# A change to a kernel

A Trainium2 kernel in raw Bass. Each change is traced through the code before it is run; then its result is given, and at the end why.

## The inputs

From the reference program:

~~~python
kernel_name = 'mk_macaron_d2_jaxref_r8_98ced8'
~~~

The reference program's inputs, by name, type and shape:

~~~text
L0_attn_x: float32 [2, 1024, 128]
L0_attn_W_attn: float32 [128, 384]
L0_attn_b_attn: float32 [384]
L0_attn_W_proj: float32 [128, 128]
L0_attn_b_proj: float32 [128]
L0_ffn_gate_w: float32 [8, 128]
L0_ffn_gate_bias: float32 [8]
L0_ffn_w1: float32 [8, 256, 128]
L0_ffn_w2: float32 [8, 128, 256]
L0_ffn_w3: float32 [8, 256, 128]
L0_ffn_sw1: float32 [256, 128]
L0_ffn_sw2: float32 [128, 256]
L0_ffn_sw3: float32 [256, 128]
L1_attn_Wq: float32 [128, 128]
L1_attn_bq: float32 [128]
L1_attn_Wk: float32 [128, 128]
L1_attn_bk: float32 [128]
L1_attn_Wv: float32 [128, 128]
L1_attn_bv: float32 [128]
L1_attn_Wo: float32 [128, 128]
L1_attn_bo: float32 [128]
L1_attn_rel_bias: float32 [32, 16]
L1_attn_W1: float32 [128, 128]
L1_attn_b1: float32 [128]
L1_attn_W2: float32 [128, 128]
L1_attn_b2: float32 [128]
L1_ffn_attn_norm_w: float32 [128]
L1_ffn_ffn_norm_w: float32 [128]
L1_ffn_qkv_w: float32 [128, 1536]
L1_ffn_qkv_b: float32 [1536]
L1_ffn_proj_w: float32 [1024, 128]
L1_ffn_proj_b: float32 [128]
L1_ffn_attn_sink: float32 [16]
L1_ffn_gate_w: float32 [128, 32]
L1_ffn_gate_b: float32 [32]
L1_ffn_W_up: float32 [32, 128, 256]
L1_ffn_W_down: float32 [32, 128, 128]
~~~

## The kernel

This version passes the check below. Parts that the changes do not touch are left out, as marked.

~~~python
import numpy as np
import concourse.bass as bass
from concourse import mybir
from contextlib import ExitStack
F32 = mybir.dt.float32
F32R = mybir.dt.float32r
BF16 = mybir.dt.bfloat16
U32 = mybir.dt.uint32
ACT = mybir.ActivationFunctionType
ALU = mybir.AluOpType
AX = mybir.AxisListType.X
D = 128
B, L = 2, 1024
T = B * L
NC = 512
NCH = T // NC
# ... lines 17 to 19 left out
def chunk(n, width=NC):
    return slice(n * width, (n + 1) * width)
class Phase:
# ... lines 23 to 25 left out
    def __enter__(self):
        self.stack, self.semaphores = ExitStack(), []
        return self
    def __exit__(self, *what):
        self.stack.__exit__(*what)
# ... lines 31 to 36 left out
    def sb(self, name, shape, dt=F32):
        return self.stack.enter_context(self.nc.sbuf_tensor(f"{self.tag}_{name}", shape, dt))
    def ps(self, name, shape=(128, NC), dt=F32):
        return self.stack.enter_context(self.nc.psum_tensor(f"{self.tag}_{name}", list(shape), dt))
    def sem(self, name):
        self.semaphores.append(self.nc.alloc_semaphore(f"{self.tag}_{name}"))
        return self.semaphores[-1]
    def block(self):
        return self.stack.enter_context(self.nc.Block())
# ... lines 46 to 61 left out
        block = p.block()
        @block.sync
        def _(sp):
            for name in sbuf:
                if name in dram:
                    sp.dma_start(sbuf[name][:], dram[name]).then_inc(loaded, 16)
            sp.wait_ge(loaded, 16 * sum(name in dram for name in sbuf))
        @block.gpsimd
        def _(pool):
            pool.memset(sbuf["zero_bf"][:], 0.0).then_inc(zeroed, 1)
            pool.memset(sbuf["mean_w"][:], 1.0 / D).then_inc(zeroed, 1)
            pool.wait_ge(zeroed, 2)
def feature_norm(nc, tag, sbuf, src, dst, eps, center=True, weight=None, second=None,
                 early=None):
    with Phase(nc, tag) as p:
        mean = [p.ps(f"mean{n}") for n in range(3)] if center else None
        power = p.ps("power", [128, NT])
        spread = [p.ps(f"spread{n}") for n in range(NCH)]
# ... lines 80 to 95 left out
        block = p.block()
        x = dst if center else src
        per_chunk = NC // 128
        @block.sync
        def _(sp):
            if early is not None:
                early.load(sp)
        def lay(engine, n, columns, columns_done, into, done):
            engine.wait_ge(columns_done, 1)
            engine.tensor_tensor(
                into[:, chunk(n)].rearrange("p (t c) -> p t c", c=128),
                sbuf["ident"][:].unsqueeze(1).to_broadcast([128, per_chunk, 128]),
                columns[:, chunk(n, per_chunk)].unsqueeze(2).to_broadcast([128, per_chunk, 128]),
                ALU.mult).then_inc(done[n % 2], 1)
        @block.gpsimd
        def _(pool):
            pool.memset(eps_col[:], eps / D ** 2).then_inc(eps_set, 1)
            for n in range(1, NCH, 2):
                lay(pool, n, inv, inv_done, diagonal, diagonals)
            for n in range(1, NCH if second is not None else 0, 2):
                lay(pool, n, inv2, inv2_done, diagonal2, diagonals2)
        @block.tensor
        def _(pe):
            if center:
                for n in range(NCH):
# ... lines 121 to 130 left out
            for n in range(NCH):
# ... lines 132 to 134 left out
            for n in range(NCH if second is not None else 0):
# ... lines 136 to 141 left out
        def _(act):
            for n in range(NCH):
                if center:
                    act.wait_ge(centered, n + 1)
                act.activation(square[:, chunk(n)], x[:, chunk(n)], ACT.Square).then_inc(squared, 1)
            act.wait_ge(eps_set, 1)
            act.wait_ge(power_done, 1)
            act.activation(dev[:], power[:], ACT.Sqrt, bias=eps_col[:, 0:1],
                           scale=1.0 / D ** 2).then_inc(dev_done, 1)
            if second is not None:
                act.wait_ge(column, 2)
                act.activation(dev[:], inv2[:], ACT.Sqrt, bias=eps_col[:, 0:1],
                               scale=1.0 / D ** 4).then_inc(dev2_done, 1)
        @block.vector
        def _(dve):
            if center:
                for n in range(NCH):
# ... lines 159 to 168 left out
            for n in range(0, NCH, 2):
                lay(dve, n, inv, inv_done, diagonal, diagonals)
            if second is not None:
# ... lines 172 to 176 left out
                for n in range(0, NCH, 2):
                    lay(dve, n, inv2, inv2_done, diagonal2, diagonals2)
            if center:
                dve.wait_ge(centered, NCH)
            for n in range(NCH):
# ... lines 182 to 197 left out
            dve.wait_ge(scaled, NCH)
def router(nc, tag, sbuf, h, cut_h, gate, bias, combine_dram, E, K, softmax_first):
    with Phase(nc, tag) as p:
        logits = p.ps("logits", [128, NT, E])
        turned = [p.ps(f"turned{n}") for n in range(NCH)]
# ... lines 203 to 214 left out
        block = p.block()
# ... lines 216 to 220 left out
        def _(pe):
            for t in range(NT):
                mm = pe.matmul(logits[:, t, :], h[:, chunk(t, 128)], gate[:, 0:E], start=True, stop=True)
            mm.then_inc(logits_done, 1)
            pe.wait_ge(combine_done, 1)
            for t in range(NT):
                mm = pe.transpose(turned[t // 4][0:E, chunk(t % 4, 128)], combine[:, t, :],
                                  sbuf["ident"][:])
                if t % 4 == 3:
                    mm.then_inc(turned_done, 1)
        @block.scalar
        def _(act):
            for n in range(NCH):
                act.activation(cut_h[0][:, chunk(n)], h[:, chunk(n)], ACT.Copy).then_inc(high_done, 1)
            act.wait_ge(shifted, 1)
            if softmax_first:
                act.activation(scores[:], biased[:], ACT.Exp).then_inc(exp_done, 1)
            else:
                act.activation(picked[:, :, 0:K], top[:, :, 0:K], ACT.Exp).then_inc(exp_done, 1)
            for n in range(NCH):
                act.wait_ge(turned_done, n + 1)
                act.activation(combine_T[:, chunk(n)], turned[n][0:E, :], ACT.Copy).then_inc(copied, 1)
# ... lines 243 to 290 left out
        def _(pool):
            pool.memset(ones[:], 1.0).then_inc(ones_set, 1)
            pool.wait_ge(ones_set, 1)
            for n in range(NCH):
                pool.wait_ge(high_done, n + 1)
                pool.tensor_tensor(cut_h[1][:, chunk(n)], h[:, chunk(n)], cut_h[0][:, chunk(n)],
                                   ALU.subtract).then_inc(low_done, 1)
            pool.wait_ge(low_done, NCH)
        @block.sync
        def _(sp):
            if softmax_first:
                sp.wait_ge(ones_set, 1)
                sp.dma_start(combine_dram[E:E + 1, :], ones[:]).then_inc(stored, 16)
            sp.wait_ge(copied, NCH)
            sp.dma_start(combine_dram[0:E, :], combine_T[:]).then_inc(stored, 16)
            sp.wait_ge(stored, 32 if softmax_first else 16)
def cut_parts(phase):
    return phase.sb("h_high", [128, T], F32R), phase.sb("h_low", [128, T], F32R)
def experts(nc, tag, sbuf, cut_h, x, weights, combine_dram, halves, routed, shared, inner=None):
    steps = NCH * halves
# ... lines 311 to 315 left out
    with Phase(nc, tag) as p:
        y = [p.ps(f"y{n}") for n in range(NCH)]
        gate_up = [p.ps(f"gate_up{s}", [128, 2, NC]) for s in range(2)]
# ... lines 319 to 326 left out
        gated = [p.sb(f"gated{s}", [128, NC]) for s in range(SLOTS)]
        hidden = [p.sb(f"hidden{s}", [128, NC]) for s in range(SLOTS)]
        high = [p.sb(f"high{s}", [128, NC], F32R) for s in range(SLOTS)]
        low = [p.sb(f"low{s}", [128, NC], F32R) for s in range(SLOTS)]
# ... lines 331 to 340 left out
        block = p.block()
# ... lines 342 to 405 left out
        def _(pe):
            pe.sem_inc(down_done, EXPERT_CREDIT)
            for n in range(NCH):
                pe.matmul(y[n][:], sbuf["zero_bf"][:, 0:128], sbuf["zero_bf"][:, :], start=True,
                          stop=False, skip_group_check=True)
            def up(it, j):
                slot, n, half = place(j % (2 * steps))
# ... lines 413 to 415 left out
                for which in range(2):
                    at = slice(half * 256 + which * 128, half * 256 + which * 128 + 128)
                    for part, (a, b) in enumerate([(w_high, h_high), (w_high, h_low), (w_low, h_high)]):
                        mm = pe.matmul(gate_up[j % 2][:, which, :], a[slot][:, at], b[:, chunk(n)],
                                       start=(part == 0), stop=(part == 2))
                mm.then_inc(gate_up_done, 1)
            def down(it, j):
                slot, n, half = place(j)
                if j % steps == 0:
                    pe.wait_ge(down_low_done, it * 2 + slot + 1 + 2)
                if j % BY_POOL == BY_POOL - 1:
                    pe.wait_ge(low_done[1], it * (2 * steps // BY_POOL) + (j + 1) // BY_POOL)
                else:
                    pe.wait_ge(low_done[0], it * (2 * steps - 2 * steps // BY_POOL) + j + 1 - j // BY_POOL)
                for a, b in [(down_high, high), (down_low, high), (down_high, low)]:
                    mm = pe.matmul(y[n][:], a[slot][:, chunk(half, 128)], b[j % SLOTS][:], start=False,
                                   stop=False, skip_group_check=True)
                mm.then_inc(down_done, 1)
            for j in range(LEAD):
                up(0, j)
            left = steps if shared else 2 * steps
            def step(it, j, following):
                if not (isinstance(it, int) and j + LEAD >= left):
                    up(it, j + LEAD)
                down(it, j)
            pair_steps(pe, step)
        @block.scalar
        def _(act):
            def silu(it, j):
                act.wait_ge(gate_up_done, it * (2 * steps) + j + 1)
                act.activation(gated[j % SLOTS][:], gate_up[j % 2][:, 0, :], ACT.Silu
                               ).then_inc(silu_done, 1)
            def cut_weights(loaded, k, slot):
                act.wait_ge(w_loaded[slot], loaded * 16)
                act.activation(w_high[slot][:], w[slot][:], ACT.Copy).then_inc(w_high_done, 1)
            def cut_down(loaded, k, slot):
                act.wait_ge(down_loaded[slot], loaded * 16)
                act.wait_ge(down_done, k * steps - steps + EXPERT_CREDIT)
                act.activation(down_high[slot][:], w_down[slot][:], ACT.Copy).then_inc(down_high_done, 1)
            def step(it, j, following):
                if not (isinstance(it, int) and j + 1 == left):
                    silu(it, j + 1)
                act.wait_ge(hidden_done, it * (2 * steps) + j + 1 + EXPERT_CREDIT)
                act.activation(high[j % SLOTS][:], hidden[j % SLOTS][:], ACT.Copy).then_inc(high_done, 1)
                at = (it + 1 + j // steps, following, (j // steps + 1) % 2)
                if following is not None and j % steps == CUT_AT:
                    cut_weights(*at)
                if following is not None and j % steps == CUT_DOWN_AT:
                    cut_down(*at)
            left = steps if shared else 2 * steps
            cut_weights(1, 0, 0)
            cut_down(1, 0, 0)
            silu(0, 0)
            pair_steps(act, step)
        @block.vector
        def _(dve):
            dve.sem_inc(product_done, STEP_CREDIT)
            dve.sem_inc(hidden_done, EXPERT_CREDIT)
            if inner is not None:
                dve.scalar_tensor_tensor(out=x[:], in0=inner[:], scalar=0.5, in1=x[:], op0=ALU.mult,
                                         op1=ALU.add).then_inc(inner_added, 1)
            def step(it, j, following):
                slot, n, half = place(j)
                s = j % SLOTS
                dve.wait_ge(silu_done, it * (2 * steps) + j + 1)
                dve.tensor_tensor(hidden[s][:], gate_up[j % 2][:, 1, :], gated[s][:],
                                  ALU.mult).then_inc(product_done, 1)
                if j % BY_POOL:
                    cut_hidden(dve, it, j - 1)
                if j % steps == 0:
                    dve.wait_ge(share_loaded[slot], it * 16 + 16)
                dve.wait_ge(product_done, it * (2 * steps) + j + 1 + STEP_CREDIT)
                dve.tensor_tensor(hidden[s][:], hidden[s][:], share[slot][:, chunk(n)],
                                  ALU.mult).then_inc(hidden_done, 1)
            pair_steps(dve, step)
            if inner is not None:
                dve.wait_ge(inner_added, 1)
            dve.wait_ge(down_done, total * steps + EXPERT_CREDIT)
            for n in range(NCH):
                dve.scalar_tensor_tensor(out=x[:, chunk(n)], in0=y[n][:], scalar=0.5,
                                         in1=x[:, chunk(n)], op0=ALU.mult,
                                         op1=ALU.add).then_inc(x_done, 1)
            dve.wait_ge(x_done, NCH)
HEADS, KV, DH = 16, 4, 64
# ... lines 500 to 506 stand in the diff
        v_acc = [p.ps(f"v_acc{s}", [128, KV * DH]) for s in range(2)]
        w, cos, sin = early["win_qkv_w"], early["win_cos"], early["win_sin"]
        bias, v_bias = early["win_qk_b"], early["win_v_b"]
        w_high = [p.sb(f"w_high{s}", [128, 256], F32R) for s in range(W_SLOTS)]
        w_low = [p.sb(f"w_low{s}", [128, 256], F32R) for s in range(W_SLOTS)]
        h_high, h_low = p.sb("h_high", [128, T], F32R), p.sb("h_low", [128, T], F32R)
# ... lines 513 to 518 stand in the diff
                                                 p.sem("rotated"))
        v_done, v_copied = p.sem("v_done"), p.sem("v_copied")
        block = p.block()
# ... lines 522 to 528 stand in the diff
            for t in range(NT):
                if t >= 2:
                    pe.wait_ge(v_copied, t - 1)
                pe.matmul(v_acc[t % 2][:], h[:, chunk(t, 128)], w[:, V_AT:], start=True,
                          stop=True).then_inc(v_done, 1)
            pe.wait_ge(h_low_done, NCH)
            for i, (m, n) in enumerate(items):
                if n == 0:
                    pe.wait_ge(w_low_done, m + 1)
                if i >= ROT:
                    pe.wait_ge(sin_done, i - ROT + 1)
                for which in range(2):
                    for part, (a, b) in enumerate([(w_high, h_high), (w_high, h_low), (w_low, h_high)]):
                        mm = pe.matmul(acc[i % ROT][:, which, :], a[m % W_SLOTS][:, chunk(which, 128)],
                                       b[:, chunk(n)], start=(part == 0), stop=(part == 2))
                mm.then_inc(acc_done, 1)
        @block.scalar
        def _(act):
            for n in range(NCH):
                act.activation(h_high[:, chunk(n)], h[:, chunk(n)], ACT.Copy).then_inc(h_high_done, 1)
            early.wait(act)
            for m in range(BLOCKS):
                if m >= W_SLOTS:
                    act.wait_ge(acc_done, (m - W_SLOTS + 1) * NCH)
                act.activation(w_high[m % W_SLOTS][:], w[:, chunk(m, 256)], ACT.Copy
                               ).then_inc(w_high_done, 1)
        @block.vector
        def _(dve):
            def cut(m):
                dve.wait_ge(w_high_done, m + 1)
                dve.tensor_tensor(w_low[m % W_SLOTS][:], w[:, chunk(m, 256)], w_high[m % W_SLOTS][:],
                                  ALU.subtract).then_inc(w_low_done, 1)
            for n in range(NCH):
                dve.wait_ge(h_high_done, n + 1)
                dve.tensor_tensor(h_low[:, chunk(n)], h[:, chunk(n)], h_high[:, chunk(n)],
                                  ALU.subtract).then_inc(h_low_done, 1)
            early.wait(dve)
            for t in range(NT):
                dve.wait_ge(v_done, t + 1)
                dve.tensor_tensor(v[:, t + 1, :], v_acc[t % 2][:], v_bias[:], ALU.add).then_inc(v_copied, 1)
                if t >= NT - W_SLOTS:
                    cut(t - (NT - W_SLOTS))
            for i, (m, n) in enumerate(items):
                if i >= 4:
                    dve.wait_ge(rotated, i - 3)
                dve.wait_ge(acc_done, i + 1)
                pairs = [(by_cos, cos, cos_done), (by_sin, sin, sin_done)]
                for which, (into, factor, done) in enumerate(pairs):
                    dve.scalar_tensor_tensor(out=into[i % 4][:], in0=acc[i % ROT][:, which, :],
                                             scalar=bias[:, which, m:m + 1], in1=factor[:, chunk(n % 2)],
                                             op0=ALU.add, op1=ALU.mult).then_inc(done, 1)
                if n == 1 and W_SLOTS <= m + W_SLOTS - 1 < BLOCKS:
                    cut(m + W_SLOTS - 1)
            dve.wait_ge(v_copied, NT)
        @block.gpsimd
        def _(pool):
            pool.memset(k[:, :, 0:128], 0.0).then_inc(zeroed, 1)
            pool.memset(v[:, 0, :], 0.0).then_inc(zeroed, 1)
            for i in range(len(items)):
                pool.wait_ge(cos_done, i + 1)
                pool.wait_ge(sin_done, i + 1)
                pool.tensor_tensor(target(i), by_cos[i % 4][:], by_sin[i % 4][:], ALU.add
                                   ).then_inc(rotated, 1)
            pool.wait_ge(rotated, len(items))
            pool.wait_ge(zeroed, 2)
HEAD_ORDER = [0, 2, 1, 3]
def window_attention(nc, tag, sbuf, dram, q, k, v, spare):
    UNITS = NT * KV
    scale = DH ** -0.5
    with Phase(nc, tag) as p:
        scores = [p.ps(f"scores{s}", [128, REP, 256]) for s in range(2)]
        turned = p.ps("turned", [128, 2, REP * 128])
        outs = [p.ps(f"outs{s}") for s in range(2)]
        mask = p.sb("mask", [128, 2, 256], BF16)
        mask_f = p.sb("mask_f", [128, 2, 256])
        ident_bf = p.sb("ident_bf", [128, 128], BF16)
        sink = p.sb("sink", [128, 2, HEADS])
        probs = [p.sb(f"probs{s}", [128, REP, 256])[:] for s in range(2)]
        probs += [spare[:, s * 1024:(s + 1) * 1024].rearrange("p (r c) -> p r c", r=REP) for s in range(2)]
        probs_T = [p.sb(f"probs_T{s}", [128, 2, REP * 128]) for s in range(4)]
# ... lines 609 to 619 left out
        block = p.block()
        @block.sync
        def _(sp):
            sp.dma_start(mask_f[:], dram["win_mask"]).then_inc(loaded, 16)
            sp.dma_start(sink[:, 0, :], dram["win_sink"]).then_inc(loaded, 16)
        @block.tensor
        def _(pe):
            pe.wait_ge(masked, 2)
            def score(u):
                t, j = u // KV, u % KV
# ... lines 630 to 652 left out
            def out(pair, kt):
# ... lines 654 to 659 left out
                for e in range(2):
                    mm = pe.matmul(outs[pair % 2][64 * e:64 * e + 64, :],
                                   v[:, t + kt, (j + e) * DH:(j + e + 1) * DH],
# ... lines 663 to 676 left out
        def _(dve):
# ... lines 678 to 686 left out
            def with_sink(u):
                j, s = u % KV, u % 4
# ... lines 689 to 692 left out
            def less_maximum(u):
                j, s = u % KV, u % 4
# ... lines 695 to 732 left out
        def _(act):
# ... lines 734 to 747 left out
            def copy_out(pair):
                t, half = pair // 2, pair % 2
                act.wait_ge(out_done, pair + 1)
                act.activation(q[:, 4 * half:4 * half + 4, chunk(t, 128)],
# ... lines 752 to 763 left out
def project(nc, tag, pieces, early, name, resid, out, load=False):
    count = len(pieces)
    with Phase(nc, tag) as p:
        acc = [p.ps(f"acc{n}") for n in range(NCH)]
        w, b = early[name + "_w"], early[name + "_b"]
        acc_done, added = p.sem("acc_done"), p.sem("added")
        block = p.block()
        @block.sync
        def _(sp):
            if load:
                early.load(sp)
        @block.tensor
        def _(pe):
            early.wait(pe)
            for n in range(NCH):
                for c in range(count):
                    mm = pe.matmul(acc[n][:], w[:, c, :], pieces[c][:, chunk(n)], start=(c == 0),
                                   stop=(c == count - 1))
                mm.then_inc(acc_done, 1)
        @block.vector
        def _(dve):
            early.wait(dve)
            for n in range(NCH):
                dve.wait_ge(acc_done, n + 1)
                dve.scalar_tensor_tensor(out=out[:, chunk(n)], in0=acc[n][:], scalar=b[:, 0:1],
                                         in1=resid[:, chunk(n)], op0=ALU.add,
                                         op1=ALU.add).then_inc(added, 1)
            dve.wait_ge(added, NCH)
def window_block(nc, tag, sbuf, dram, x, h):
    with Phase(nc, tag) as p:
        u = p.sb("u", [128, T])
        with Phase(nc, tag + "s") as inner:
            q = inner.sb("q", [128, 8, T])
            k = inner.sb("k", [128, KV, T + 128])
            v = inner.sb("v", [128, NT + 1, KV * DH])
# ... lines 799 to 818 left out
def transform(nc, tag, h, early, name, out):
    with Phase(nc, tag) as p:
# ... lines 821 to 823 left out
        block = p.block()
        @block.tensor
        def _(pe):
            early.wait(pe)
            for i in range(NCH):
                pe.matmul(acc[i][:], w[:, 0, :], h[:, chunk(i)], start=True, stop=True).then_inc(acc_done, 1)
        @block.scalar
        def _(act):
            early.wait(act)
            for i in range(NCH):
                act.wait_ge(acc_done, i + 1)
                act.activation(out[:, chunk(i)], acc[i][:], ACT.Identity, bias=b[:, 0:1]).then_inc(copied, 1)
class Narrow:
    def __init__(self, phase, dram, positions_split):
# ... lines 838 to 840 left out
        self.q_slot = [phase.sb(f"q_slot{s}", [128, 2, 4, NC], BF16) for s in range(3)]
# ... lines 842 to 858 left out
    def store_part(self, sp):
# ... lines 860 to 863 left out
        for half in range(2):
            dst = self.dram["q_parts"][i, :, half, :, :].rearrange("d n q -> n d q")
            if self.positions_split:
                self.stores += self.store(sp, dst, self.q_parts[64 * half:64 * half + 64, i, :], self.stored)
                continue
            for b in range(B):
                sp.dma_start(dst[b * NH:(b + 1) * NH, :, :],
                             self.q_parts[:, i, chunk(2 * b + half)]).then_inc(self.stored, 16)
# ... lines 872 to 887 left out
def qkv_in_parts(nc, tag, dram, narrow, h, early, name, v):
    ROT = 6
    positions_split = narrow.positions_split
    order = ([2] if v is not None else []) + [0, 1]
    VALUES = NCH if v is not None else 0
    items = [(m, n) for m in order for n in range(NCH)]
    with Phase(nc, tag) as p:
        acc = [p.ps(f"acc{s}") for s in range(ROT)]
        w, b = early[name + "_w"], early[name + "_b"]
        rest = [p.sb(f"rest{s}", [128, NC]) for s in range(ROT)]
# ... lines 898 to 900 left out
        block = p.block()
# ... lines 902 to 904 left out
        def _(sp):
            if v is not None:
                sp.wait_ge(v_done, VALUES)
                narrow.store(sp, dram["v_heads"][:, 0, :, :], v[:], narrow.v_stored)
            for m, i in narrow.unstored[:1 if positions_split else 2 * PARTS]:
                sp.wait_ge(cut[i], NCH * (m + 1))
                narrow.store_part(sp)
        @block.gpsimd
        def _(pool):
            narrow.prepare_values(pool)
            narrow.prepare_slots(pool, [0, 1])
            pool.wait_ge(narrow.set, narrow.sets)
        @block.tensor
        def _(pe):
            early.wait(pe)
            for i, (m, n) in enumerate(items):
                if i - ROT in range(VALUES):
                    pe.wait_ge(v_done, i - ROT + 1)
                elif i >= ROT:
                    pe.wait_ge(left[0], i - ROT - VALUES + 1)
                pe.matmul(acc[i % ROT][:], w[:, m, :], h[:, chunk(n)], start=True, stop=True
                          ).then_inc(acc_done, 1)
# ... lines 927 to 930 left out
        def _(act):
            early.wait(act)
            for i in range(len(items) + 2):
                if i < VALUES:
                    m, n = items[i]
                    act.wait_ge(acc_done, i + 1)
                    act.activation(v[:, chunk(n)], acc[i % ROT][:], ACT.Identity, bias=b[:, m:m + 1]
                                   ).then_inc(v_done, 1)
                for piece in range(PARTS):
                    if i - piece in pieces:
                        act.wait_ge(left[piece], i - piece - VALUES + 1)
                        act.activation(part(i - piece, piece), rest[(i - piece) % ROT][:], ACT.Copy
                                       ).then_inc(cut[piece], 1)
        @block.vector
        def _(dve):
            early.wait(dve)
            for i in range(VALUES, len(items) + PARTS - 1):
                if i < len(items):
                    if i - ROT in pieces:
                        dve.wait_ge(cut[PARTS - 1], i - ROT - VALUES + 1)
                    dve.wait_ge(acc_done, i + 1)
                    m = items[i][0]
                    dve.tensor_scalar(rest[i % ROT][:], acc[i % ROT][:], b[:, m:m + 1], None,
                                      ALU.add).then_inc(left[0], 1)
                for piece in range(1, PARTS):
                    k = i - piece
                    if k in pieces:
                        dve.wait_ge(cut[piece - 1], k - VALUES + 1)
                        dve.wait_ge(left[piece - 1], k - VALUES + 1)
                        dve.tensor_tensor(rest[k % ROT][:], rest[k % ROT][:], part(k, piece - 1),
                                          ALU.subtract).then_inc(left[piece], 1)
def narrow_attention(nc, tag, sbuf, dram, narrow, causal):
    scale = HD ** -0.5 if causal else 1.0
    granules = []
    for qh in range(2):
        for kt in range(GRANULE_TILES):
            lo = max(qh * NC, kt * 128) if causal else qh * NC
            if lo < (qh + 1) * NC:
                granules.append((qh, kt, lo, (qh + 1) * NC - lo))
    items = []
    for qh in range(2):
        for qt in range(4 * qh, 4 * qh + 4):
            for hh in range(4):
                keys = (qt + 1) * 128 if causal else L
                items += [("score", qt, hh, k0, min(NC, keys - k0)) for k0 in range(0, keys, NC)]
# ... lines 976 to 985 left out
    with Phase(nc, tag) as p:
        m_bank = [p.ps(f"m_bank{s}") for s in range(3)]
        e_bank = [p.ps(f"e_bank{s}", [128, 2, NC]) for s in range(2)]
# ... lines 989 to 991 left out
        probs = [p.sb(f"probs{s}", [128, 4, NC]) for s in range(2)]
        o_sb = [p.sb(f"o_sb{s}", [128, NC]) for s in range(2)]
# ... lines 994 to 1010 left out
        block = p.block()
# ... lines 1012 to 1103 left out
        def _(pe):
# ... lines 1105 to 1123 left out
            def scores(group, s, g, pair):
# ... lines 1125 to 1128 left out
                for a in range(2):
                    hh = 2 * pair + a
                    diagonal = causal and lo == kt * 128
                    mm = pe.matmul(e_bank[pair][:, a, 0:width], k_slot[s][:, hh, chunk(kt, 128)],
                                   q_slot[s][:, qh, hh, lo - qh * NC:], start=True, stop=not diagonal)
# ... lines 1134 to 1137 left out
            def values(group, s, g):
# ... lines 1139 to 1144 left out
                at = lo - qh * NC
# ... lines 1146 to 1173 left out
        def _(dve):
            dve.sem_inc(m_taken, 3)
            def m_item(group, s, m):
# ... lines 1177 to 1185 left out
                dve.tensor_reduce(maxima[:, k0 // NC, col:col + 1], bank[:, 0:width], AX,
# ... lines 1187 to 1239 left out
        block = p.block()
        heads = narrow.v_heads
        @block.gpsimd
        def _(pool):
            narrow.prepare_slots(pool, [2])
            pool.wait_ge(narrow.set, narrow.sets)
        @block.tensor
        def _(pe):
            early.wait(pe)
            for t in range(NT):
                if t >= 4:
                    pe.wait_ge(copied, t - 3)
                pe.matmul(acc[t % 4][:], h[:, chunk(t, 128)], w[:], start=True, stop=True
                          ).then_inc(acc_done, 1)
        @block.vector
        def _(dve):
            early.wait(dve)
            for t in range(NT):
                b_at, kt = t // GRANULE_TILES, t % GRANULE_TILES
                dve.wait_ge(acc_done, t + 1)
                dve.tensor_tensor(heads[:, 4 * b_at:4 * b_at + 4, kt, :, 0:HD],
                                  acc[t % 4][:].rearrange("p (g e d) -> p g e d", g=4, e=4),
                                  b[:].rearrange("p (g e d) -> p g e d", g=4, e=4),
                                  ALU.add).then_inc(copied, 1)
# ... lines 1264 to 1270 left out
        block = p.block()
# ... lines 1272 to 1294 left out
        def _(dve):
            dve.wait_ge(compact_loaded, 16)
            dve.reciprocal(compact[:], compact[:]).then_inc(inverted, 1)
            dve.wait_ge(loaded, 16 * count)
            dve.tensor_tensor(att[:], att[:], inverse[:], ALU.mult).then_inc(scaled, 1)
            dve.wait_ge(scaled, 1)
            if add is not None:
                dve.tensor_tensor(att[:], att[:], extra[:], ALU.add).then_inc(scaled, 1)
                dve.wait_ge(scaled, 2)
# ... lines 1304 to 1317 left out
def turn_values(nc, tag, sbuf, dram, narrow, v_true):
    width = 2 * SPAN + 2
    with Phase(nc, tag) as p:
# ... lines 1321 to 1325 left out
        table_acc = p.ps("table_acc", [NH, 2, NC])
# ... lines 1327 to 1331 left out
        block = p.block()
        heads = narrow.v_heads
        @block.sync
        def _(sp):
            sp.dma_start(hot[:], dram["bucket_hot"]).then_inc(table_loaded, 16)
            sp.dma_start(rel[:], dram["rel_bias"]).then_inc(table_loaded, 16)
            sp.wait_ge(narrow.v_stored, 16 * HD)
            for b in range(B):
                sp.dma_start(v[:, b, :], dram["v_heads"][b * NH:(b + 1) * NH, 0, :, :]).then_inc(loaded, 16)
            sp.wait_ge(table_copied, 2)
            sp.dma_start(dram["bias_table"], table[:]).then_inc(table_stored, 16)
            narrow.store_part(sp)
            sp.wait_ge(table_stored, 16)
        @block.gpsimd
        def _(pool):
            narrow.prepare_slots(pool, [2])
            pool.wait_ge(narrow.set, narrow.sets)
        @block.tensor
        def _(pe):
            pe.wait_ge(table_loaded, 32)
            pe.matmul(table_acc[:, 0, :], rel[:], hot[:, 0:NC], start=True, stop=True).then_inc(table_done, 1)
            pe.matmul(table_acc[:, 1, 0:width - NC], rel[:], hot[:, NC:width], start=True,
                      stop=True).then_inc(table_done, 1)
            pe.wait_ge(loaded, 16 * B)
            for t in range(2 * NT):
                if t == NT:
                    pe.wait_ge(sorted_, B)
                if t >= 4:
                    pe.wait_ge(copied, t - 3)
                src = v if t < NT else ordered
                pe.transpose(acc[t % 4][:], src[:, (t % NT) // 8, chunk(t % 8, 128)],
                             sbuf["ident"][:]).then_inc(done, 1)
        @block.scalar
        def _(act):
            act.wait_ge(table_done, 2)
            act.activation(table[:, 0:NC], table_acc[:, 0, :], ACT.Copy).then_inc(table_copied, 1)
            act.activation(table[:, NC:width], table_acc[:, 1, 0:width - NC], ACT.Copy).then_inc(table_copied, 1)
            act.wait_ge(loaded, 16 * B)
            for b in range(B):
                act.activation(ordered[:, b, :].rearrange("p (t c) -> p c t", c=NH),
                               v[:, b, :].rearrange("p (c t) -> p c t", c=NH), ACT.Copy
                               ).then_inc(sorted_, 1)
        @block.vector
        def _(dve):
            for t in range(2 * NT):
                b, kt = (t % NT) // 8, t % 8
                dve.wait_ge(done, t + 1)
                if t < NT:
                    dve.tensor_copy(heads[:, 4 * b:4 * b + 4, kt, :, 0:HD],
                                    acc[t % 4][:].rearrange("p (g e d) -> p g e d", g=4, e=4)
                                    ).then_inc(copied, 1)
                else:
                    dve.tensor_copy(v_true[:, b, kt, :], acc[t % 4][:]).then_inc(copied, 1)
# ... lines 1385 to 1390 left out
        after = p.sb("after", [128, B, 6, 128])
        before = p.sb("before", [128, B, 6, 128])
# ... lines 1393 to 1398 left out
        block = p.block()
# ... lines 1400 to 1402 left out
        def _(sp):
            sp.dma_start(flip[:], dram["flip"]).then_inc(loaded, 16)
            base = dram["bias_table"]
            for h in range(NH):
                if h >= 4:
                    sp.wait_ge(head_done, h - 3)
                src = bass.AP(tensor=base.tensor, offset=base.offset + h * width,
                              ap=[[1, 128], [1, 640]])
                sp.dma_start(window[h % 4][:], src).then_inc(window_loaded[h % 4], 16)
            sp.wait_ge(out_copied, NT)
            for b in range(B):
                sp.dma_start(dram["bias_out"][b * NH:(b + 1) * NH, :, :], out[:, chunk(b, L)]
                             ).then_inc(narrow.bias_stored, 16)
# ... lines 1416 to 1448 left out
        def _(pool):
            for i in range(6):
                for s, sums in enumerate((after, before)):
                    at = 5 - i if s == 0 else i
                    tile = at + 2 if s == 0 else at
                    if i == 0:
                        pool.tensor_copy(sums[:, :, at, :], v[:, :, tile, :]).then_inc(summed[s], 1)
                    else:
                        pool.wait_ge(summed[s], i)
                        pool.tensor_tensor(sums[:, :, at, :], sums[:, :, at + 1 if s == 0 else at - 1, :],
                                           v[:, :, tile, :], ALU.add).then_inc(summed[s], 1)
        @block.scalar
        def _(act):
            while narrow.unstored:
                narrow.store_part(act)
            for t in range(NT):
                b, qt = t // 8, t % 8
                act.wait_ge(turn_done, t + 1)
                act.activation(out[:, chunk(b, L)].rearrange("p (c t) -> p c t", c=NH)[:, :, chunk(qt, 8)],
                               turned[t % 2][:].rearrange("p (t c) -> p c t", c=NH),
                               ACT.Copy).then_inc(out_copied, 1)
        @block.vector
        def _(dve):
            for g in range(4):
                dve.wait_ge(head_done, 4 * g + 4)
                for b in range(B):
                    last = dve.tensor_copy(
                        mixed[:, b, :, chunk(g, 32)].rearrange("p t (e d) -> p e t d", e=4),
                        acc[g % 2][:, :, chunk(b, 64)].rearrange("p e (t d) -> p e t d", d=HD))
                last.then_inc(group_copied, 1)
# ... lines 1479 to 1481 left out
        block = p.block()
        @block.vector
        def _(dve):
            dve.tensor_tensor(x[:], x[:], y[:], ALU.add).then_inc(added, 1)
            dve.wait_ge(added, 1)
# ... lines 1487 to 1501 left out
        project(nc, tag + "z", [h], early, "enc_o", u, u)
        feature_norm(nc, tag + "f", sbuf, u, u, 0.0)
        transform(nc, tag + "h", u, early, "enc_1", h)
        project(nc, tag + "i", [h], early, "enc_2", u, u)
        feature_norm(nc, tag + "j", sbuf, u, u, 0.0)
        add_to(nc, tag + "k", x, u)
def mixture(nc, tag, sbuf, dram, x, h):
    feature_norm(nc, tag + "n", sbuf, x, h, EPS)
    with Phase(nc, tag) as p:
        cut_h = cut_parts(p)
        router(nc, tag + "r", sbuf, h, cut_h, sbuf["moe_gate"], sbuf["moe_bias"][:], dram["combine8"],
               8, 2, True)
        experts(nc, tag + "e", sbuf, cut_h, x, dram["moe_w"], dram["combine8"], halves=2, routed=8,
                shared=True)
def build(nc, dram, out):
    Phase.cleared = []
    with ExitStack() as stack:
        sbuf = {}
        for name, shape, dt in [
            ("x", [128, T], F32), ("ident", [128, 128], F32), ("mean_w", [128, 128], F32),
            ("zero_bf", [128, NC], BF16), ("iota", [128, 32], F32),
            ("moe_gate", [128, 8], F32), ("moe_bias", [128, 8], F32),
            ("win_norm", [128, 2], F32), ("win_gate", [128, 32], F32), ("win_gate_b", [128, 32], F32),
        ]:
            sbuf[name] = stack.enter_context(nc.sbuf_tensor(name, shape, dt))
        x = sbuf["x"]
        load_constants(nc, dram, sbuf)
        h = stack.enter_context(nc.sbuf_tensor("h", [128, T], F32))
        mixture(nc, "f1", sbuf, dram, x, h)
        causal_block(nc, "a1", sbuf, dram, x, h)
        mixture(nc, "f2", sbuf, dram, x, h)
        window_block(nc, "g1", sbuf, dram, x, h)
        encoder_block(nc, "b1", sbuf, dram, x, h)
        window_block(nc, "g2", sbuf, dram, x, h)
        with Phase(nc, "store") as p:
            stored = p.sem("stored")
            block = p.block()
            @block.sync
            def _(sp):
                sp.dma_start(out, x[:]).then_inc(stored, 16)
                sp.wait_ge(stored, 16)
def host_arrays(i):
    a = {}
    f = lambda v: np.ascontiguousarray(v, dtype=np.float32)
    a["x"] = f(np.asarray(i["L0_attn_x"]).reshape(T, D).T)
    a["ident"] = f(np.eye(128))
    a["iota"] = f(np.tile(np.arange(32), (128, 1)))
    a["moe_gate"] = f(np.asarray(i["L0_ffn_gate_w"]).T)
    a["moe_bias"] = f(np.tile(np.asarray(i["L0_ffn_gate_bias"]), (128, 1)))
    w1, w2, w3 = (np.concatenate([np.asarray(i[f"L0_ffn_w{k}"]), np.asarray(i[f"L0_ffn_sw{k}"])[None]])
                  for k in (1, 2, 3))
    packed = []
    for half in range(2):
        rows = slice(half * 128, half * 128 + 128)
        packed += [w1[:, rows, :].transpose(0, 2, 1), w3[:, rows, :].transpose(0, 2, 1)]
    for half in range(2):
        packed.append(w2[:, :, half * 128:half * 128 + 128].transpose(0, 2, 1))
    a["moe_w"] = f(np.concatenate(packed, axis=2))
    w, b = np.asarray(i["L0_attn_W_attn"]), np.asarray(i["L0_attn_b_attn"])
    a["attn_qk_w"] = f(w[:, :256].reshape(D, 2, D))
    a["attn_qk_b"] = f(b[:256].reshape(2, D).T)
    a["attn_v_w"], a["attn_v_b"] = f(w[:, 256:]), f(np.tile(b[256:], (128, 1)))
    a["attn_proj_w"] = f(np.asarray(i["L0_attn_W_proj"])[:, None, :])
    a["attn_proj_b"] = f(np.asarray(i["L0_attn_b_proj"])[:, None])
    r, c = np.arange(128)[:, None], np.arange(128)[None, :]
    a["causal_mask"] = f(np.stack([np.where(c <= r, 0.0, MASKED), np.where(c >= r, 0.0, MASKED)], 1))
    e = lambda name: np.asarray(i["L1_attn_" + name])
    a["enc_qkv_w"] = f(np.stack([e(n).T for n in ("Wq", "Wk", "Wv")], 1))
    a["enc_qkv_b"] = f(np.stack([e(n) for n in ("bq", "bk", "bv")], 1))
    for name, w, b in (("o", "Wo", "bo"), ("1", "W1", "b1"), ("2", "W2", "b2")):
        a[f"enc_{name}_w"], a[f"enc_{name}_b"] = f(e(w).T[:, None, :]), f(e(b)[:, None])
    a["rel_bias"] = f(e("rel_bias"))
    a["flip"] = f(np.eye(128)[::-1])
    apart = np.arange(2 * SPAN + 2) - SPAN
    n = np.abs(apart)
    exact = BUCKETS // 4
    large = exact + (np.log(np.maximum(n, 1).astype(np.float32) / exact) / np.log(128 / exact)
                     * (BUCKETS // 2 - exact)).astype(np.int32)
    bucket = (apart < 0) * (BUCKETS // 2) + np.where(n < exact, n, np.minimum(large, BUCKETS // 2 - 1))
    a["bucket_hot"] = f(bucket[None, :] == np.arange(BUCKETS)[:, None])
# ... lines 1582 to 1591 stand in the diff
    position = np.arange(L, dtype=np.float32) / np.float32(32.0)
    frequency = np.float32(1.0) / np.float32(150000.0) ** (np.arange(0, DH, 2, dtype=np.float32) / np.float32(DH))
    angle = (position[None, :] * frequency[:, None]).astype(np.float32)
    rows = np.tile(np.repeat(np.arange(DH // 2), 2), 2)
    sign = np.where(np.arange(128) % 2 == 0, -1.0, 1.0)[:, None]
    a["win_cos"], a["win_sin"] = f(np.cos(angle)[rows]), f(np.sin(angle)[rows] * sign)
    qi, ki = np.arange(128)[:, None], np.arange(128)[None, :]
    before, own = np.where(ki >= qi, 0.0, MASKED), np.where(ki <= qi, 0.0, MASKED)
    masks = np.stack([np.concatenate([before, own], 1), np.concatenate([np.full((128, 128), MASKED), own], 1)], 1)
    a["win_mask"] = f(masks)
    sink = g("attn_sink")
    a["win_sink"] = f(np.tile(sink.reshape(KV, REP)[:, HEAD_ORDER].reshape(-1), (128, 1)))
    a["win_norm"] = f(np.stack([g("attn_norm_w"), g("ffn_norm_w")], 1))
    proj = g("proj_w").reshape(2, 2, REP, DH, D)[:, :, HEAD_ORDER]
    a["win_proj_w"] = f(proj.transpose(1, 3, 0, 2, 4).reshape(128, 8, D))
    a["win_proj_b"] = f(g("proj_b")[:, None])
    a["win_gate"], a["win_gate_b"] = f(g("gate_w")), f(np.tile(g("gate_b"), (128, 1)))
    up = g("W_up")
    a["win_experts"] = f(np.concatenate([up[:, :, 128:], up[:, :, :128], g("W_down")], axis=2))
    return a
SCRATCH = {"combine8": ([9, T], F32), "combine32": ([32, T], F32),
           "q_parts": ([PARTS, HD, 2, B * NH, NC], BF16), "k_parts": ([B * NH, PARTS, HD, L], BF16),
           "v_heads": ([B * NH, 1, HD, L], F32), "bias_out": ([B * NH, HD, L], F32),
           "bias_table": ([NH, 2 * SPAN + 2], F32),
           "inverse_totals": ([B * NH, L], F32), "heads_out": ([B * NH, HD + 1, L], F32)}
def declare(nc, arrays):
    dram = {name: nc.dram_tensor(f"in_{name}", list(a.shape), mybir.dt.from_np(a.dtype),
                                 kind="ExternalInput").ap() for name, a in arrays.items()}
    for name, (shape, dt) in SCRATCH.items():
        dram[name] = nc.dram_tensor(f"scratch_{name}", shape, dt).ap()
    out = nc.dram_tensor("out_0", [D, T], F32, kind="ExternalOutput").ap()
    return dram, out
def kernel(**inputs):
    import concourse.bacc as bacc
    from concourse.bass_utils import run_bass_kernel_spmd as run
    arrays = host_arrays(inputs)
    nc = bacc.Bacc("TRN2", target_bir_lowering=False, num_devices=1)
    dram, out = declare(nc, arrays)
    build(nc, dram, out)
    r = run(nc, [{f"in_{name}": a for name, a in arrays.items()}], core_ids=[0])
    return np.ascontiguousarray(r.results[0]["out_0"].T).reshape(B, L, D)
~~~

## The check

Each version is built for the chip and then run in the instruction-level simulator with its race detector on. The run must end, and the outputs must be finite and agree with the reference within bounds. A version can fail by a data race, a semaphore race, a deadlock, NaN or inf, wrong values, a read of memory that it has not written, or a refusal by the build. The simulator fills memory that was never written with NaN and refuses most reads of bytes that still belong to an earlier tile.

## Change 1, to the kernel above

~~~diff
--- before.py
+++ after.py
@@ -500,7 +500,7 @@
 REP = HEADS // KV
 WINDOW = 128
 def window_qkv(nc, tag, h, q, k, v, early):
-    ROT, BLOCKS, W_SLOTS = 3, 12, 3
+    ROT, BLOCKS, W_SLOTS = 3, 10, 3
     V_AT = BLOCKS * 256
     with Phase(nc, tag) as p:
         acc = [p.ps(f"acc{s}", [128, 2, NC]) for s in range(ROT)]
@@ -513,6 +513,7 @@
         by_cos = [p.sb(f"by_cos{s}", [128, NC]) for s in range(4)]
         by_sin = [p.sb(f"by_sin{s}", [128, NC]) for s in range(4)]
         zeroed = p.sem("zeroed")
+        upper_spread, lower_spread = [p.sem(f"upper_spread{m}") for m in range(2)], p.sem("lower_spread")
         h_high_done, h_low_done = p.sem("h_high_done"), p.sem("h_low_done")
         w_high_done, w_low_done = p.sem("w_high_done"), p.sem("w_low_done")
         acc_done, cos_done, sin_done, rotated = (p.sem("acc_done"), p.sem("cos_done"), p.sem("sin_done"),
@@ -522,7 +523,18 @@
         items = [(m, n) for m in range(BLOCKS) for n in range(NCH)]
         def target(i):
             m, n = items[i]
-            return q[:, m, chunk(n)] if m < 8 else k[:, m - 8, 128 + n * NC:128 + (n + 1) * NC]
+            return k[:, 2 * m, 128 + n * NC:128 + (n + 1) * NC] if m < 2 else q[:, m - 2, chunk(n)]
+        @block.sync
+        def _(sp):
+            for m in range(2):
+                sp.wait_ge(rotated, NCH * (m + 1))
+                for half in (0, 64):
+                    sp.dma_start(k[half:half + 64, 2 * m + 1, 128:], k[64:128, 2 * m, 128:]
+                                 ).then_inc(upper_spread[m], 16)
+            for m in range(2):
+                sp.wait_ge(upper_spread[m], 32)
+                sp.dma_start(k[64:128, 2 * m, 128:], k[0:64, 2 * m, 128:]).then_inc(lower_spread, 16)
+            sp.wait_ge(lower_spread, 32)
         @block.tensor
         def _(pe):
             early.wait(pe)
@@ -1582,10 +1594,9 @@
     g = lambda name: np.asarray(i["L1_ffn_" + name])
     w, b = g("qkv_w"), g("qkv_b")
     k_at, v_at = HEADS * DH, HEADS * DH + KV * DH
-    columns = np.concatenate([np.arange(k_at)] + [np.tile(np.arange(k_at + j * DH, k_at + (j + 1) * DH), 2)
-                                                  for j in range(KV)])
+    columns = np.concatenate([np.arange(k_at, v_at), np.arange(k_at)])
     partners = columns.reshape(-1, 2)[:, ::-1].reshape(-1)
-    both = np.stack([columns.reshape(12, 128), partners.reshape(12, 128)], 1)
+    both = np.stack([columns.reshape(10, 128), partners.reshape(10, 128)], 1)
     a["win_qkv_w"] = f(np.concatenate([w[:, both.reshape(-1)], w[:, v_at:]], axis=1))
     a["win_qk_b"] = f(b[both].transpose(2, 1, 0))
     a["win_v_b"] = f(np.tile(b[v_at:], (128, 1)))
~~~

### Trace

1. The diff, in order.
 - `BLOCKS` goes from 12 to 10, which moves `V_AT` from 3072 to 2560.
 - Three semaphores are added: `upper_spread0`, `upper_spread1` and `lower_spread`.
 - `target(i)` sends blocks 0 and 1 to `k[:, 0]` and `k[:, 2]`, and blocks 2 to 9 to `q[:, 0..7]`.
 - A new sync stream issues six SBUF to SBUF DMAs inside `k`.
 - On the host, `columns`, `partners` and the reshape of `both` change. They feed `win_qkv_w` and `win_qk_b`.

2. Host shapes. `k_at` is 1024 and `v_at` is 1280. `columns` is `arange(1024, 1280)` followed by `arange(1024)`, 1280 entries in all, which fills `reshape(10, 128)`. `partners` swaps each pair and has the same length. `both` is [10, 2, 128], so flattened it gives 2560 columns. The value columns follow, 256 wide, for 2816 in total. `w[:, V_AT:]` is then `w[:, 2560:2816]`, 256 columns, which fits `v_acc` of `KV * DH` = 256. `b[both].transpose(2, 1, 0)` is [128, 2, 10], and `bias[:, which, m:m + 1]` reaches m = 9. The device allocation behind `early` is in omitted lines. No printed line fixes its width at 12 blocks, and `declare` takes the DRAM shape from the array.

3. Do the rotary tables suit a block holding two different key heads? `rows` is `np.tile(np.repeat(np.arange(32), 2), 2)`, so partitions 0-63 and 64-127 carry the same 64-row pattern, and `sign` alternates with parity. Key block 0 has head 0 below and head 1 above, each with dimension 0..63 in order. That is the layout query blocks have always had. The angles match.

4. Query placement. Block 2 holds columns 0..127 and lands in `q[:, 0]`. Block 9 holds columns 896..1023 and lands in `q[:, 7]`. The old code put columns `m*128` into `q[:, m]`, so the contents agree.

5. Weight slots with ten blocks. Scalar cuts m = 0, 1, 2 freely, and for m = 3 waits `acc_done` 4. For m = 9 it waits `(9 - 3 + 1) * 4` = 28. Vector performs `cut(0..2)` at t = 13, 14, 15. In the item loop the test `3 <= m + 2 < 10` admits m = 1..7, giving cuts 3..9. That makes ten increments of `w_low_done`, and the tensor stream's last wait is `m + 1` = 10. Does any of these wait on itself? At item (1, 1), i = 5, vector has passed `acc_done` 6 and then needs `w_high_done` 4, which scalar gives after `acc_done` 4. At (7, 1), i = 29, vector has passed 30 and scalar needs 28. No cycle forms, and slot `(m + 2) % 3` was last read by block m - 1, whose matmuls are counted by `acc_done` 4m.

6. The accumulator rotation: `items` is 40 long. Tensor at i = 3 waits `sin_done` 1, and at i = 39 waits 37. Both products read `acc[i % 3]`, and `sin_done` is the second on vector. `cos_done` comes from the earlier operation on the same strictly FIFO queue. These lines depend on i alone and the smaller count leaves them intact. Pool ends with `rotated` 40 and waits for `len(items)`, also 40.

7. First sync trip. With m = 0, `sp.wait_ge(rotated, 4)` is met after items 0..3, each a Pool add into `k[:, 0, 128 + n*512 : ...]`. Can 4 be reached by other increments? Only Pool increments `rotated`, once per item in order, so the four must be these. The Trainium skill on GPSIMD says completion is signalled when all eight cores are done and the writes have landed, so the DMA sees finished bytes. It copies `k[64:128, 0, 128:]` into `k[0:64, 1, 128:]` and `k[64:128, 1, 128:]`. Each side is 64 partitions of 2048 fp32, that is 8192 contiguous bytes, and `k` has `T + 128` = 2176 columns, so both ends stay in bounds. The partition is dim 0 in every pattern. The two destinations are disjoint and nothing else writes `k[:, 1]` past column 128.

8. Second sync trip. With m = 1 the wait is 8, covering items 4..7 in `k[:, 2]`. The copies go to `k[:, 3]`. Pool meanwhile writes `q[:, 0]` onward, which is a different tensor.

9. The overwrite. `sp.dma_start(k[64:128, 2 * m, 128:], k[0:64, 2 * m, 128:])` destroys what the upper copies read. The Trainium skill on DMA warns that queue order does not order two DMAs, and that only the full increment means all data landed. The line before it is `sp.wait_ge(upper_spread[m], 32)`. Exactly two DMAs increment `upper_spread[m]`, 16 each, so 32 needs both in full. A shared semaphore across m would have been ambiguous; there is one per m. The source `k[0:64, 2m]` and destination `k[64:128, 2m]` do not overlap. For m = 0 the copies of m = 1 may still run, but they touch only heads 2 and 3.

10. Final contents: head 0 in both halves of `k[:, 0]`, head 1 in both of `k[:, 1]`, head 2 in `k[:, 2]`, head 3 in `k[:, 3]`. This is the old duplicated layout, formed by exact fp32 copies.

11. Padding. `pool.memset(k[:, :, 0:128], 0.0)` covers columns 0..127 of all four heads; every DMA starts at column 128. Their bytes are disjoint, so nothing needs ordering, and the attention still finds the zeros.

12. Does anything outlive the block? `sp.wait_ge(lower_spread, 32)` needs both lower DMAs in full, and the upper ones were waited on before. The sync stream had no printed body here before, so nothing is displaced. The waits form a chain from Pool to sync with no edge back, so no deadlock arises. The new semaphores come from `p.sem`, which registers them with the phase; the clearing lines are omitted.

13. Weighing. The riskiest new access is the overwrite of `k[64:128, 2m, 128:]`, closed by `sp.wait_ge(upper_spread[m], 32)`; the consumers are covered by the wait on `lower_spread`. Column packing, bias and slot counts agree at ten blocks. What remains open is the omitted allocation for `early`. The forecast is a pass.

Verdict before the run: it passes the check (chance of passing: 90 in 100).

### Result

The version passed the check. It also gave the right result on a Trainium2 chip.

## Why change 1 passed

A near version failed with a semaphore race:

~~~text
SemaphoreRace: SP (I-7394) waits for semaphore $123 g1q_upper_spread >= 32, which can be met by SP (I-7388) (incremented it to 16), SP (I-7389) (incremented it to 32) and also by SP (I-7391) (incremented it to 48), SP (I-7392) (incremented it to 64): on hardware the wait may pass after either.
~~~

From that version to this one:

~~~diff
--- before.py
+++ after.py
@@ -514,5 +514,5 @@
         by_sin = [p.sb(f"by_sin{s}", [128, NC]) for s in range(4)]
         zeroed = p.sem("zeroed")
-        upper_spread, lower_spread = p.sem("upper_spread"), p.sem("lower_spread")
+        upper_spread, lower_spread = [p.sem(f"upper_spread{m}") for m in range(2)], p.sem("lower_spread")
         h_high_done, h_low_done = p.sem("h_high_done"), p.sem("h_low_done")
         w_high_done, w_low_done = p.sem("w_high_done"), p.sem("w_low_done")
@@ -531,7 +531,7 @@
                 for half in (0, 64):
                     sp.dma_start(k[half:half + 64, 2 * m + 1, 128:], k[64:128, 2 * m, 128:]
-                                 ).then_inc(upper_spread, 16)
+                                 ).then_inc(upper_spread[m], 16)
             for m in range(2):
-                sp.wait_ge(upper_spread, 32 * (m + 1))
+                sp.wait_ge(upper_spread[m], 32)
                 sp.dma_start(k[64:128, 2 * m, 128:], k[0:64, 2 * m, 128:]).then_inc(lower_spread, 16)
             sp.wait_ge(lower_spread, 32)
~~~

The riskiest line is `sp.dma_start(k[64:128, 2 * m, 128:], k[0:64, 2 * m, 128:])`. It overwrites the bytes that both upper copies of the same m read. It is held back by `sp.wait_ge(upper_spread[m], 32)`: each `upper_spread[m]` receives exactly two increments of 16, both from the copies of that m, so 32 means that both have landed.

The near version used one `upper_spread` and waited for `32 * (m + 1)`. Its message says that I-7394's wait for 32 can be met by I-7388 and I-7389, and also by I-7391 and I-7392, which reach 64. The two pairs are likely the copies of m = 0 and m = 1. All four are issued before the first wait for `upper_spread`.

The deciding rule is the Trainium skill's page on DMA: placing two DMAs on one queue does not order their completion, since nothing orders DMAs across the 16 engines, and when DMAs in flight share a semaphore, one's early engine completions can fill the count of another. The wait could then pass while an m = 0 copy still reads `k[64:128, 0]`, and a key head could be corrupted, where the overwrite and the read are on different engines. That harm is not run.

The upstream side also holds. `sp.wait_ge(rotated, NCH * (m + 1))` counts adds issued by Pool alone, and `sp.wait_ge(lower_spread, 32)` demands both lower copies in full, so sharing that semaphore across m leaves no ambiguity.

The trace in hindsight. The forecast was right. Step 9 decided it: it found the overwrite, counted two increments of 16 per `upper_spread[m]`, and noted that a semaphore shared across m would have been ambiguous, which is what the near version's message reports. Recounted: cuts 3 to 9 for m = 1 to 7, last `w_low_done` wait 10, last `sin_done` wait 37, 40 items, 2816 weight columns, 8192 bytes per partition in each copy. Two points rested on omitted lines: the device allocation behind `early` in step 2, and the clearing of semaphores in step 12. The pass settles both for this build in the simulator, and the right result on the chip agrees.

To carry over. When a DMA overwrites what earlier DMAs read, and several groups of those readers are in flight before the first wait, check that each group has its own semaphore and that the awaited value is the group's full sum, or that one wait counts every increment of all the groups, or that the uncounted increments are ordered after the wait or after the counted ones.
